# A change to a kernel

A Trainium2 kernel in raw Bass. Each change is traced through the code before it is run; then its result is given, and at the end why.

## The inputs

From the reference program:

~~~python
kernel_name = 'mk_prb_d1_jaxref_r4_b363d1'
_drawn_inputs = setup_inputs
def setup_inputs(seed: int=0):
    np.random.seed(seed)
    _w = jnp.asarray
    def _L0_attn_setup():
        import jax, jax.numpy as jnp
        import numpy as np
        BSZ, L, D, N = (2, 512, 256, 16)
        key = jax.random.key(seed)
        ks = jax.random.split(key, 6)
        x = jax.random.normal(ks[0], (BSZ, L, D), dtype=jnp.float32)
        A = -0.5 - 0.5 * jax.random.uniform(ks[1], (D, N), dtype=jnp.float32)
        s = 1.0 / np.sqrt(D)
        W_delta = jax.random.normal(ks[2], (D, D), dtype=jnp.float32) * s
        delta_bias = jnp.zeros((D,), dtype=jnp.float32)
        W_B = jax.random.normal(ks[3], (D * N, D), dtype=jnp.float32) * s
        W_C = jax.random.normal(ks[4], (D * N, D), dtype=jnp.float32) * s
        return {'x': x, 'A': A, 'W_delta': W_delta, 'delta_bias': delta_bias, 'W_B': W_B, 'W_C': W_C}
    _L0_attn_in = _L0_attn_setup()
    def _L0_ffn_setup():
        import jax, jax.numpy as jnp
        import numpy as np
        E = 8
        K = 2
        D = 256
        P = 1024
        key = jax.random.key(seed)
        ks = jax.random.split(key, 8)
        s = lambda fan_in: 1.0 / np.sqrt(fan_in)
        x = jax.random.normal(ks[0], (2, 512, D), dtype=jnp.float32)
        W1 = jax.random.normal(ks[1], (E, D, P), dtype=jnp.float32) * s(D)
        b1 = jax.random.normal(ks[2], (E, P), dtype=jnp.float32) * 0.01
        W2 = jax.random.normal(ks[3], (E, P, D), dtype=jnp.float32) * s(P)
        b2 = jax.random.normal(ks[4], (E, D), dtype=jnp.float32) * 0.01
        Wr = jax.random.normal(ks[5], (D, E), dtype=jnp.float32) * s(D)
        br = jax.random.normal(ks[6], (E,), dtype=jnp.float32) * 0.01
        return {'x': x, 'W1': W1, 'b1': b1, 'W2': W2, 'b2': b2, 'Wr': Wr, 'br': br}
    _L0_ffn_in = _L0_ffn_setup()
    _d = {'L0_attn_x': _L0_attn_in['x'], 'L0_attn_A': _L0_attn_in['A'], 'L0_attn_W_delta': _L0_attn_in['W_delta'], 'L0_attn_delta_bias': _L0_attn_in['delta_bias'], 'L0_attn_W_B': _L0_attn_in['W_B'], 'L0_attn_W_C': _L0_attn_in['W_C'], 'L0_ffn_W1': _L0_ffn_in['W1'], 'L0_ffn_b1': _L0_ffn_in['b1'], 'L0_ffn_W2': _L0_ffn_in['W2'], 'L0_ffn_b2': _L0_ffn_in['b2'], 'L0_ffn_Wr': _L0_ffn_in['Wr'], 'L0_ffn_br': _L0_ffn_in['br']}
    _x0 = _d['L0_attn_x']
    _d['L0_attn_x'] = jax.random.normal(jax.random.fold_in(jax.random.key(seed), 1), (2, 2048, 256), dtype=_x0.dtype)
    del _x0
    return _d
def setup_inputs(seed=0):
    import zlib
    import numpy as np
    out = dict(_drawn_inputs(seed))
    spreads = {'L0_attn_delta_bias': (0.0, 0.1)}
    factors = {'L0_ffn_b1': 38.052, 'L0_ffn_b2': 25.632, 'L0_ffn_br': 5.714}
    for name, (base, spread) in spreads.items():
        noise = np.random.default_rng([zlib.crc32(name.encode()), seed]).standard_normal(out[name].shape)
        drawn = base * np.exp(spread * noise) if base else spread * noise
        out[name] = jnp.asarray(drawn.astype(out[name].dtype))
    for name, factor in factors.items():
        out[name] = (out[name] * factor).astype(out[name].dtype)
    return out
~~~

## The kernel

This version passes the check below. Parts that the changes do not touch are left out, as marked.

~~~python
from contextlib import ExitStack
import concourse.bass as bass
import concourse.mybir as mybir
from concourse.alu_op_type import AluOpType as ALU
F32 = mybir.dt.float32
F16 = mybir.dt.float16
I32 = mybir.dt.int32
U32 = mybir.dt.uint32
ACT = mybir.ActivationFunctionType
AX = mybir.AxisListType
P = 128
B, L, D = 2, 2048, 256
T = B * L
N = 16
E = 8
F = 1024
KC = D // P
FC = F // P
NT = T // P
CH = 512
CT = CH // P
NCH = T // CH
RCH = L // CH
EPS = 1e-5
WSCALE = 64.0
BT = 256
BS = BT // P
NBLK = 2 * T // BT + E - 1
NSLOT = NBLK * BT
MAXB = T // BT
BIG = 3.0e38
TILES = KC * N
PIECE = 1024
NPIECE = 4
class Chain:
    def __init__(self, eng, sem):
        self.eng, self.sem, self.n = eng, sem, 0
# ... lines 38 to 44 left out
        for kc in range(KC):
# ... lines 46 to 51 left out
def softplus_parts(nc, act, keep, src, z_ready, z_count, chain, chain_at, taken, ln_done):
    act.wait_ge(z_ready, z_count)
    for hf in range(KC):
        bias = keep["dbias"][:, hf:hf + 1]
        nc.scalar.activation(keep["zt"][:, hf], src[hf][:], ACT.Abs, scale=1.0 / WSCALE, bias=bias).then_inc(chain, 1)
        ins = nc.scalar.activation(keep["rel"][:, hf], src[hf][:], ACT.Relu, scale=1.0 / WSCALE, bias=bias)
        if taken is not None:
            ins.then_inc(taken, 1)
    act.wait_ge(chain, chain_at + KC)
    nc.scalar.activation(keep["zt"][:], keep["zt"][:], ACT.Exp, scale=-1.0).then_inc(chain, 1)
    act.wait_ge(chain, chain_at + (KC + 1))
    nc.scalar.activation(keep["zt"][:], keep["zt"][:], ACT.Ln, bias=1.0).then_inc(ln_done, 1)
def prologue(nc, io, keep, banks, ctx):
    def sb(name, shape, dt):
        return ctx.enter_context(nc.sbuf_tensor(name, shape, dt))
    def sem(name):
        return ctx.enter_context(nc.semaphore(name))
    GN = 2
    GW = GN * D
    NG = N // GN
    stB, stC = (keep["yall"][:, m:m + 2].rearrange("p a b c -> p (a b c)").rearrange(
        "p (r c m) -> p r c m", r=2, c=KC) for m in (0, 2))
    xall = keep["xall"]
    xcur = sb("xcur", [P, 2, CT, D], F32)
    stWd = sb("stWd", [P, KC, D], F32)
    Wd = keep["Wd"]
# ... lines 78 to 82 left out
    rstd = sb("rstd", [P, NT], F32)
    va = sb("va", [P, NT], F32)
    vb = sb("vb", [P, NT], F32)
    ident = keep["ident"]
    ones = sb("ones", [P, P], F16)
    tri = sb("tri", [P, P], F16)
    rev = sb("rev", [P, E], F32)
# ... lines 90 to 93 left out
    zero = keep["yall"][:, NCH - 1, 0, 0:D]
# ... lines 95 to 97 left out
    XP = 4
    x_in = [sem(f"x_in{k}") for k in range(XP)]
    consts = sem("consts")
# ... lines 101 to 109 left out
    var_ready = sem("var_ready")
    std_ready = sem("std_ready")
    xn_ready = sem("xn_ready")
    xn_kept = sem("xn_kept")
    c_scaled = sem("c_scaled")
    xt_ready = sem("xt_ready")
    xt_hi = sem("xt_hi")
    xt_lo = sem("xt_lo")
    gap_ready = sem("gap_ready")
    gap_exp = sem("gap_exp")
    cnt_ready = sem("cnt_ready")
# ... lines 121 to 128 left out
    WB = keep["WB"][:].rearrange("p h c n d -> p h c (n d)")
    WC = keep["WC"][:].rearrange("p h c n d -> p h c (n d)")
    xT = keep["xT"]
    def router_sb(name):
        return sb(name, [P, NT, E], F32)
# ... lines 134 to 136 left out
    M = sb("M", [P, E, NT], F32)
    cs = sb("cs", [P, E, NT], F32)
    rowc = sb("rowc", [P, E], F16)
    before = sb("before", [P, E], F32)
# ... lines 141 to 146 left out
    ebf = sb("ebf", [P, NBLK], F32)
    def xt_at(part, kc, i, par, lo=0, n=CH):
        return xT[:, bass.ds(i * 2 + par, 1), part, kc, lo:lo + n].squeeze(1)
    block = ctx.enter_context(nc.Block())
    @block.sync
    def _(sp):
        for k in range(XP):
            tiles = slice(k * NT // XP, (k + 1) * NT // XP)
            sp.dma_start(xall[:, tiles, :], io["x_tok"][:, tiles, :]).then_inc(x_in[k], 16)
        sp.dma_start(stWd[:], io["WdT"].rearrange("(c p) m -> p c m", p=P)).then_inc(small_in, 16)
        sp.dma_start(stWr[:], io["Wr"].rearrange("(c p) m -> p c m", p=P)).then_inc(small_in, 16)
        sp.dma_start(brb[:], io["br"].partition_broadcast(P)).then_inc(small_in, 16)
        sp.dma_start(keep["A"][:], io["A"].rearrange("(h p) n -> p h n", p=P)).then_inc(small_in, 16)
        sp.dma_start(keep["dbias"][:], io["dbias"]).then_inc(small_in, 16)
        with sp.Fori(0, NG // 2) as i:
            for par in range(2):
                sp.wait_ge(b_lo, i * 2 + (par + 1))
                sp.wait_ge(c_lo, i * 2 + (par + 1))
                at = i * (2 * GW) + par * GW
                sp.dma_start(stB[:, par], wb_v[:, :, bass.ds(at, GW)]).then_inc(wgrp_in[par], 16)
                sp.dma_start(stC[:, par], wc_v[:, :, bass.ds(at, GW)]).then_inc(wgrp_in[par], 16)
        sp.wait_ge(zero_set, 1)
        sp.dma_start(io["xs"].rearrange("(p r) d -> p r d", p=P),
                     zero.unsqueeze(1).broadcast_to([P, NSLOT // P, D])).then_inc(keep["zeros_out"], 16)
    @block.gpsimd
    def _(pool):
        pool.sem_inc(c_lo, 2)
        nc.gpsimd.memset(zero, 0.0).then_inc(zero_set, 1)
        nc.gpsimd.memset(ident[:], 0.0)
        nc.gpsimd.memset(tri[:], 1.0)
        nc.gpsimd.memset(ones[:], 1.0)
        nc.gpsimd.memset(wscale[:], WSCALE)
        nc.gpsimd.memset(one_r[:], 1.0).then_inc(consts, 1)
        pool.wait_ge(consts, 1)
        nc.gpsimd.affine_select(out=ident[:], in_=ident[:], compare_op=ALU.not_equal, fill=1.0, base=0,
                                pattern=[[-1, P]], channel_multiplier=1)
        nc.gpsimd.affine_select(out=tri[:], in_=tri[:], compare_op=ALU.is_gt, fill=0.0, base=0,
                                pattern=[[1, P]], channel_multiplier=-1)
        nc.gpsimd.iota(rev[:], pattern=[[-1, E]], base=E, channel_multiplier=0,
                       allow_small_or_imprecise_dtypes=True)
        nc.gpsimd.iota(thr[:], pattern=[[BT, MAXB]], base=0, channel_multiplier=0,
                       allow_small_or_imprecise_dtypes=True)
        nc.gpsimd.iota(blk[:], pattern=[[1, NBLK]], base=0, channel_multiplier=0,
                       allow_small_or_imprecise_dtypes=True).then_inc(consts, 1)
        with pool.Fori(0, NG // 2) as i:
            for par in range(2):
                pool.wait_ge(c_hi, i * 2 + (par + 1))
                nc.gpsimd.tensor_tensor(stC[:, par], stC[:, par],
                                        wscale[:].unsqueeze(2).broadcast_to(list(stC[:, par].shape)),
                                        ALU.mult).then_inc(c_scaled, 1)
                pool.wait_ge(c_scaled, i * 2 + (par + 1))
                at = i * (2 * GW) + par * GW
                nc.gpsimd.tensor_tensor(WC[:, 1, :, bass.ds(at, GW)], stC[:, par], WC[:, 0, :, bass.ds(at, GW)],
                                        ALU.subtract).then_inc(c_lo, 1)
        pool.wait_ge(ln_ready, 1)
        nc.gpsimd.tensor_tensor(dcur[:, 0], rel[:, 0], zt[:, 0], ALU.add).then_inc(delta_ready, 1)
        pool.wait_ge(delta_ready, 1)
    @block.scalar
    def _(act):
        act.wait_ge(small_in, 80)
        nc.scalar.activation(stWd[:], stWd[:], ACT.Copy, scale=WSCALE).then_inc(act_chain, 1)
        nc.scalar.activation(stWr[:], stWr[:], ACT.Copy, scale=WSCALE).then_inc(act_chain, 1)
        act.wait_ge(act_chain, 2)
        nc.scalar.activation(Wd[:, 0], stWd[:], ACT.Copy).then_inc(wd_hi, 1)
        nc.scalar.activation(Wr[:, 0], stWr[:], ACT.Copy).then_inc(wd_hi, 1)
        act.wait_ge(var_ready, 1)
        nc.scalar.activation(va[:], vb[:], ACT.Sqrt).then_inc(std_ready, 1)
        def weight_group(i, par):
            at = i * (2 * GW) + par * GW
            act.wait_ge(wgrp_in[par], i * 32 + 32)
            nc.scalar.activation(WB[:, 0, :, bass.ds(at, GW)], stB[:, par], ACT.Copy, scale=WSCALE).then_inc(b_hi, 1)
            nc.scalar.activation(WC[:, 0, :, bass.ds(at, GW)], stC[:, par], ACT.Copy, scale=WSCALE).then_inc(c_hi, 1)
        with act.Fori(0, NCH // 2) as i:
            for par in range(2):
                weight_group(i, par)
                for kc in range(KC):
                    act.wait_ge(xt_ready, i * (2 * KC) + ((par + 2) * KC + kc + 1))
                    nc.scalar.activation(xt_at(0, kc, i, par), banks[par * KC + kc][:], ACT.Copy).then_inc(xt_hi, 1)
        softplus_parts(nc, act, keep, banks[4:6], z_ready, 1, z_chain, 0, None, ln_ready)
        act.wait_ge(gap_ready, 1)
        nc.scalar.activation(keep["w"][:, 1, :], keep["w"][:, 0, :], ACT.Exp).then_inc(gap_exp, 1)
    @block.vector
    def _(dve):
        v = nc.vector
        dve.sem_inc(xn_kept, 2)
        dve.sem_inc(b_lo, 2)
        dve.sem_inc(xt_lo, 2 * KC)
        for k in range(XP):
            dve.wait_ge(x_in[k], 16)
            with dve.Fori(k * NT // XP // 4, (k + 1) * NT // XP // 4) as i:
                for q in range(4):
                    one = bass.ds(i * 4 + q, 1)
                    v.bn_stats(stats[:, one, :].rearrange("p a b -> p (a b)"),
                               xall[:, one, :].rearrange("p a b -> p (a b)")).then_inc(stat_chain, 1)
        ch = Chain(dve, stat_chain)
        ch.n = NT
# ... lines 243 to 259 left out
        v.reciprocal(keep["rA"][:], keep["A"][:])
        v.tensor_tensor(Wd[:, 1], stWd[:], Wd[:, 0], ALU.subtract).then_inc(wd_lo, 1)
        v.tensor_tensor(Wr[:, 1], stWr[:], Wr[:, 0], ALU.subtract).then_inc(wd_lo, 1)
        with dve.Fori(0, NCH // 2) as i:
            for par in range(2):
                dve.wait_ge(xn_kept, i * 2 + (par + 1))
                dve.wait_ge(xt_ready, i * (2 * KC) + KC * (par + 1))
                for q in range(CT):
                    t = i * (2 * CT) + (par * CT + q)
                    ins = v.tensor_scalar(xcur[:, par, q, :], xall[:, bass.ds(t, 1), :].rearrange("p a b -> p (a b)"),
                                          mean[:, bass.ds(t, 1)], rstd[:, bass.ds(t, 1)],
                                          ALU.subtract, ALU.mult)
                ins.then_inc(xn_ready, 1)
                dve.wait_ge(xn_ready, i * 2 + (par + 1))
                v.tensor_scalar(xall[:, bass.ds(i * (2 * CT) + par * CT, CT), :], xcur[:, par], 1.0, None,
                                ALU.mult).then_inc(xn_kept, 1)
            for par in range(2):
                at = i * (2 * GW) + par * GW
                dve.wait_ge(b_hi, i * 2 + (par + 1))
                v.scalar_tensor_tensor(WB[:, 1, :, bass.ds(at, GW)], stB[:, par], WSCALE, WB[:, 0, :, bass.ds(at, GW)],
                                       ALU.mult, ALU.subtract).then_inc(b_lo, 1)
                for kc in range(KC):
                    dve.wait_ge(xt_hi, i * (2 * KC) + (par * KC + kc + 1))
                    v.tensor_tensor(xt_at(1, kc, i, par), banks[par * KC + kc][:], xt_at(0, kc, i, par),
                                    ALU.subtract).then_inc(xt_lo, 1)
        dve.wait_ge(sc_ready, NCH)
        dve.wait_ge(consts, 2)
        def per_token(ap):
            return ap.unsqueeze(2).broadcast_to([P, NT, E])
        def per_expert(ap):
            return ap.unsqueeze(1).broadcast_to([P, NT, E])
        sc_ps = banks[6][:, 0:NT * E].rearrange("p (i e) -> p i e", e=E)
# ... lines 292 to 333 left out
    @block.tensor
    def _(pe):
        mm = nc.tensor.matmul
        pe.sem_inc(xt_ready, 2 * KC)
        pe.wait_ge(consts, 2)
        pe.wait_ge(wd_lo, 2)
        with pe.Fori(0, NCH // 2) as i:
            for par in range(2):
                pe.wait_ge(xn_ready, i * 2 + par + 1)
                pe.wait_ge(xt_lo, i * (2 * KC) + KC * (par + 1))
                for kc in range(KC):
                    for q in range(CT):
                        ins = nc.tensor.transpose(banks[par * KC + kc][:, q * P:(q + 1) * P],
                                                  xcur[:, par, q, kc * P:(kc + 1) * P], ident[:])
                    ins.then_inc(xt_ready, 1)
            for par in range(2):
                at = i * (2 * CH) + par * CH
                pe.wait_ge(xt_lo, i * (2 * KC) + (par + 3) * KC)
                for q in range(CT):
                    n = 0
                    for kc in range(KC):
                        for a, b in ((0, 0), (0, 1), (1, 0), (1, 1)):
                            n += 1
                            ins = mm(banks[6][:, bass.ds(i * (2 * CT * E) + (par * CT + q) * E, E)],
                                     xt_at(a, kc, i, par, q * P, P), Wr[:, b, kc, :],
                                     start=(n == 1), stop=(n == 4 * KC))
                ins.then_inc(sc_ready, 1)
        project_z(nc, keep, banks[4:6], 0, z_ready)
        pe.wait_ge(cnt_ready, 1)
        mm(banks[7][:, 0:E], tri[:], rowc[:], start=True, stop=True)
        mm(banks[7][:, E:2 * E], ones[:], rowc[:], start=True, stop=True).then_inc(cnt_sum, 1)
def scan_phase(nc, io, keep, banks, ctx, row):
    split_weights, combine = row == 0, row == 1
    def sb(name, shape, dt):
        return ctx.enter_context(nc.sbuf_tensor(f"{name}_{row}", shape, dt))
    def sem(name):
        return ctx.enter_context(nc.semaphore(f"{name}_{row}"))
    AR = 4
# ... lines 372 to 396 left out
    U_CR, UX_CR, H_CR, HC_CR, ACC_CR, ST_CR, D_CR = 2, 1, AR, 2, 1, AR, 1
    ACCS = TILES - KC
    Z_AT, Z_LOG, D_NEXT, D_HERE = 3, 6, 20, 2
# ... lines 400 to 424 left out
    STEPS = 2 * CT
    def tile(s):
        return s // N, s % N
# ... lines 428 to 443 left out
    def add_x(eng, ops, c, g, last, done):
        eng.wait_ge(xres_in[g], c * 16 + 16)
        eng.wait_ge(o_step, group_at(c, g, last) * STEPS + 2 * STEPS)
        ops.tensor_tensor(ob[:, g], ob[:, g], xres[:, g], ALU.add).then_inc(done, 1)
    PIECES = E * NPIECE // RCH
    EPC = E // RCH
    STRIDE = 3
# ... lines 451 to 457 left out
    def _(sp):
        if split_weights:
            with sp.Fori(0, RCH) as c:
                for k in range(PIECES):
                    par = k % 2
                    ex = c * EPC + k // NPIECE
                    pc = k % NPIECE
                    sp.wait_ge(p_lo, c * PIECES + (k + 1))
                    if pc < KC:
                        src = io["W1"][bass.ds(ex, 1), pc * P:(pc + 1) * P, :].rearrange("a p f -> p (a f)")
                        sp.dma_start(wst[:, par, :], src).then_inc(piece_in[par], 16)
                    else:
                        fc = (pc - KC) * (FC // 2)
                        src = io["W2"][bass.ds(ex, 1), fc * P:(fc + FC // 2) * P, :]\
                            .rearrange("a (c p) d -> p (a c) d", p=P)
                        sp.dma_start(wst[:, par, :].rearrange("p (c d) -> p c d", d=D), src).then_inc(piece_in[par], 16)
                    if k >= 1:
                        store_piece(sp, c, k - 1)
                store_piece(sp, c, PIECES - 1)
            for par in range(2):
                sp.wait_ge(piece_out[par], (RCH * PIECES // 2 + 1) * 16)
        def body(c, last):
            order = (1, 0) if last else (0, 1)
            for g in order:
                sp.wait_ge(o_ready, c * 2 + (g + 1))
                sp.dma_start(xres[:, g], io["x_tok"][:, group_tiles(c, g, last), :]).then_inc(xres_in[g], 16)
            for g in order:
                if last and g == 0:
                    sp.wait_ge(closing_ready, 1)
                else:
                    sp.wait_ge(o_ready, group_at(c, g, last) + 3)
                sp.dma_start(io["out_tok"][:, group_tiles(c, g, last), :], ob[:, g]).then_inc(out_sent[g], 16)
        if combine:
            chunks(sp, body)
            for g in range(2):
                sp.wait_ge(out_sent[g], (RCH + 1) * 16)
    @block.scalar
    def _(act):
        act.sem_inc(state_saved, ST_CR)
        if split_weights:
            act.wait_ge(keep["zeros_out"], 16)
        act.sem_inc(z_taken, KC)
        def save_state(c, s):
            act.wait_ge(h_done, c * TILES + (s + 1 + H_CR))
            nc.scalar.activation(state[:, s:s + 1], hb[:, s % AR, CH - 1:CH], ACT.Copy).then_inc(state_saved, 1)
        def body(c, last):
            for s in range(TILES):
                hf, n = tile(s)
                if n == 0:
                    act.wait_ge(delta_done, c * 2 + (hf + 1))
                act.wait_ge(h_done, c * TILES + (s + 1))
                nc.scalar.activation(aexp[:, s % AR], dcur[:, hf, :], ACT.Exp,
                                     scale=A[:, hf, n:n + 1]).then_inc(a_ready, 1)
                if s >= 3:
                    save_state(c, s - 3)
                if s == Z_LOG and not last:
                    act.wait_ge(delta_done, c * 2 + 2)
                    softplus_parts(nc, act, keep, Ops, z_ready, c + 1, z_chain, c * (KC + 1), z_taken, ln_done)
                if split_weights and s % STRIDE == 1 and s // STRIDE < PIECES:
                    k = s // STRIDE
                    par = k % 2
                    act.wait_ge(piece_in[par], (c * (PIECES // 2) + (k // 2 + 1)) * 16)
                    nc.scalar.activation(wst[:, par, :], wst[:, par, :], ACT.Copy, scale=WSCALE).then_inc(p_scaled, 1)
                    act.wait_ge(piece_out[par], (c * (PIECES // 2) + (k // 2 + 1)) * 16)
                    act.wait_ge(p_scaled, c * PIECES + (k + 1))
                    nc.scalar.activation(whl[:, par, 0, :], wst[:, par, :], ACT.Copy).then_inc(p_hi, 1)
                if combine and s in (5, 19) and not (last and s == 5):
                    take_y(c, s // 19, last)
            for s in range(TILES - 3, TILES):
                save_state(c, s)
            if last:
                take_y(c, 0, last)
        def take_y(c, g, last):
            act.wait_ge(acc_done, (c + (1 if last and g == 0 else 0)) * ACCS + 1)
            act.wait_ge(turned, group_at(c, g, last) + 1)
            nc.scalar.activation(ycur[:, g], yall[:, bass.ds(group_chunk(c, g, last), 1)].squeeze(1), ACT.Copy,
                                 scale=1.0 / (WSCALE * WSCALE)).then_inc(ycur_done, 1)
        chunks(act, body)
    @block.gpsimd
    def _(pool):
        pool.sem_inc(ux_done, UX_CR)
        pool.sem_inc(delta_done, D_CR)
        if split_weights:
            pool.sem_inc(p_lo, 2)
            pool.sem_inc(piece_out[0], 16)
            pool.sem_inc(piece_out[1], 16)
            pool.wait_ge(keep["zeros_out"], 16)
        if combine:
            pool.sem_inc(out_sent[0], 16)
            pool.sem_inc(out_sent[1], 16)
            pool.sem_inc(o_ready, 2)
        def body(c, last, scatter=()):
            pool.wait_ge(ux_done, c * TILES + 1)
            nc.gpsimd.tensor_tensor(x32[:], chunk(xT, c)[:, 0], chunk(xT, c)[:, 1], ALU.add).then_inc(x32_done, 1)
            pool.wait_ge(x32_done, c + 1)
            if combine:
                pool.wait_ge(o_ready, c * 2 + 2)
                for g in range(2):
                    ins = nc.gpsimd.tensor_copy(sidx[:, g], keep["slot"][:, :, group_tiles(c, g, last)])
                ins.then_inc(idx_done, 1)
                pool.wait_ge(idx_done, c + 1)
            for s in range(TILES):
                hf, n = tile(s)
                pool.wait_ge(u_done, c * TILES + (s + 1 + U_CR))
                pool.wait_ge(h_done, c * TILES + (s + AR - 1))
                nc.gpsimd.tensor_tensor(uxb[:, s % 2], ub[:, s % 2], x32[:, hf], ALU.mult).then_inc(ux_done, 1)
                if s == D_HERE:
                    pool.wait_ge(a_ready, c * TILES + 1)
                    nc.gpsimd.tensor_tensor(dcur[:, 1], rel[:, 1], zt[:, 1], ALU.add).then_inc(delta_done, 1)
                if s == D_NEXT and not last:
                    pool.wait_ge(a_ready, c * TILES + N)
                    pool.wait_ge(ln_done, c + 1)
                    nc.gpsimd.tensor_tensor(dcur[:, 0], rel[:, 0], zt[:, 0], ALU.add).then_inc(delta_done, 1)
                if split_weights and s % STRIDE == 2 and s // STRIDE < PIECES:
                    k = s // STRIDE
                    par = k % 2
                    pool.wait_ge(p_hi, c * PIECES + (k + 1))
                    nc.gpsimd.tensor_tensor(whl[:, par, 1, :], wst[:, par, :], whl[:, par, 0, :],
                                            ALU.subtract).then_inc(p_lo, 1)
                for i, k in scatter[s // 2:s // 2 + 1] if s % 2 == 0 else ():
                    nc.gpsimd.indirect_dma_start(
                        out=io["xs"], out_offset=bass.IndirectOffsetOnAxis(keep["slot"][:, k, i:i + 1], 0),
                        in_=keep["xall"][:, i, :], in_offset=None).then_inc(keep["scattered"], 16)
                if combine and s == 19 and not last:
                    add_x(pool, nc.gpsimd, c, 0, last, o_ready)
                if combine and s == 31:
                    add_x(pool, nc.gpsimd, c, 1, last, o_ready)
                if combine and s < 4 * CT:
                    g, q, k = s // (2 * CT), s % (2 * CT) // 2, s % 2
                    nc.gpsimd.indirect_dma_start(
                        out=gat[:, g, q, k, :], out_offset=None, in_=io["ys"],
                        in_offset=bass.IndirectOffsetOnAxis(sidx[:, g, k, q:q + 1], 0)).then_inc(gathered[g], 16)
        if split_weights:
            todo = [(i, k) for i in range(NT) for k in range(2)]
            for c in range(RCH):
                body(c, False, todo[c * len(todo) // RCH:(c + 1) * len(todo) // RCH])
            pool.wait_ge(keep["scattered"], len(todo) * 16)
        else:
            chunks(pool, body)
# ... lines 597 to 670 left out
    def _(pe):
        mm = nc.tensor.matmul
        if combine:
            pe.sem_inc(turned, 2)
        def project(bank, W, c, s, done):
            hf, n = tile(s)
            k = 0
            for kc in range(KC):
                for a, b in ((0, 0), (0, 1), (1, 0)):
                    k += 1
                    ins = mm(bank[:], W[:, a, kc, n, hf * P:(hf + 1) * P], chunk(xT, c)[:, b, kc, :],
                             start=(k == 1), stop=(k == 3 * KC))
            ins.then_inc(done, 1)
        def project_c(c, s):
            pe.wait_ge(hc_done, c * TILES + (s + 1))
            project(Cps[s % 2], WC, c, s, C_ready)
        def turn(c, g, last):
            pe.wait_ge(ycur_done, group_at(c, g, last) + 1)
            pe.wait_ge(o_step, group_at(c, g, last) * STEPS + CT)
            pe.wait_ge(z_taken, (c + (0 if last else 1)) * KC + KC)
            for q in range(CT):
                for hf in range(KC):
                    col = q % 2 * D + hf * P
                    ins = nc.tensor.transpose(Ops[q // 2][:, col:col + P], ycur[:, g, hf, q * P:(q + 1) * P],
                                              keep["ident"][:])
            ins.then_inc(turned, 1)
        def body(c, last):
            for s in range(TILES):
                pe.wait_ge(u_done, c * TILES + (s + 1))
                project(Bps[s % 2], WB, c, s, B_ready)
                if s >= 1:
                    project_c(c, s - 1)
                if s == Z_AT and not last:
                    if combine:
                        pe.wait_ge(o_step, c * (2 * STEPS) + CT)
                    pe.wait_ge(z_taken, c * KC + KC)
                    project_z(nc, keep, Ops, c + (row * RCH + 1), z_ready)
                if combine and s == 8 and not last:
                    turn(c, 0, last)
                if combine and s == 21:
                    turn(c, 1, last)
            project_c(c, TILES - 1)
            if last:
                turn(c, 0, last)
        chunks(pe, body)
def expert_phase(nc, io, keep, banks, ctx):
    def sb(name, shape, dt):
        return ctx.enter_context(nc.sbuf_tensor(name, shape, dt))
    def sem(name):
        return ctx.enter_context(nc.semaphore(name))
# ... lines 721 to 723 left out
    w2 = sb("w2", [P, 2, 2, 2, FC // 2, D], F16)
    b1 = sb("b1", [P, 2, FC], F32)
    b2 = sb("b2", [P, 2, D], F32)
    xb = sb("xb", [P, 2, BS, D], F32)
    xbt = sb("xbt", [P, 2, 2, KC, BT], F16)
    h32 = sb("h32", [P, FC, BT], F32)
    yo = sb("yo", [P, 2, BS, D], F32)
    Hps, Tps, Yps = banks[0:4], banks[4:6], banks[6:8]
# ... lines 732 to 735 left out
    T_done = sem("T_done")
    H_done = sem("H_done")
    Y_done = sem("Y_done")
    xhi_done = sem("xhi_done")
    xlo_done = sem("xlo_done")
    gelu_done = sem("gelu_done")
    hhi_done = sem("hhi_done")
    hlo_done = sem("hlo_done")
    y_taken = sem("y_taken")
    PAIRS = FC // 2
# ... lines 746 to 749 left out
    def _(sp):
        def load_slots(b, par):
            sp.wait_ge(T_done, b + 1)
            sp.dma_start(xb[:, par], xs_v[:, bass.ds(b, 1)].rearrange("p b s d -> p (b s) d")).then_inc(xb_in[par], 16)
        def load_w1(b, par):
            ex = sp.value_load(keep["eblk"][0:1, bass.ds(b, 1)], min_val=0, max_val=E - 1)
            sp.wait_ge(H_done, b * PAIRS + PAIRS)
            sp.wait_ge(gelu_done, b * FC + FC)
            sp.dma_start(w1[:, par], io["wsplit"][bass.ds(ex, 1), :, 0:KC].rearrange("a p c h f -> p (a c) h f"))\
                .then_inc(w1_in[par], 16)
            sp.dma_start(b1[:, par], io["b1"][bass.ds(ex, 1)].rearrange("a p c -> p (a c)")).then_inc(w1_in[par], 16)
        def store(b, par):
            sp.wait_ge(y_taken, b + (1 + 2))
            sp.dma_start(ys_v[:, bass.ds(b, 1)].rearrange("p b s d -> p (b s) d"), yo[:, par]).then_inc(y_out[par], 16)
        sp.sem_inc(y_out[0], 16)
        sp.sem_inc(y_out[1], 16)
        sp.wait_ge(keep["scattered"], 2 * NT * 16)
        load_slots(0, 0)
        load_w1(0, 0)
        load_slots(1, 1)
        load_w1(1, 1)
        load_slots(2, 0)
        load_w1(2, 0)
        load_slots(3, 1)
        with sp.Fori(0, (NBLK - 5) // 2) as i:
            for m in range(2):
                load_w1(i * 2 + (m + 3), (m + 1) % 2)
                load_slots(i * 2 + (m + 4), m)
                store(i * 2 + m, m)
        load_w1(NBLK - 2, 1)
        load_slots(NBLK - 1, 0)
        store(NBLK - 5, 0)
        load_w1(NBLK - 1, 0)
        for b in range(NBLK - 4, NBLK):
            store(b, b % 2)
        sp.wait_ge(y_out[0], (NBLK // 2 + 2) * 16)
        sp.wait_ge(y_out[1], (NBLK // 2 + 1) * 16)
    @block.gpsimd
    def _(pool):
        def load(b, par):
            ex = pool.value_load(keep["eblk"][0:1, bass.ds(b, 1)], min_val=0, max_val=E - 1)
            pool.wait_ge(y_taken, b + 1)
            pool.dma_start(w2[:, par].rearrange("p c h f d -> p c h (f d)"),
                           io["wsplit"][bass.ds(ex, 1), :, KC:NPIECE].rearrange("a p c h f -> p (a c) h f"))\
                .then_inc(w2_in[par], 16)
            pool.dma_start(b2[:, par], io["b2"][bass.ds(ex, 1), :].broadcast_to([P, D])).then_inc(w2_in[par], 16)
        pool.wait_ge(w1_in[0], 32)
        with pool.Fori(0, NBLK // 2) as i:
            for par in range(2):
                load(i * 2 + par, par)
        load(NBLK - 1, 0)
    @block.tensor
    def _(pe):
        mm = nc.tensor.matmul
        pe.sem_inc(T_done, 2)
        pe.sem_inc(H_done, 2 * PAIRS)
        pe.sem_inc(Y_done, 2)
        def turn(b, par, half):
            pe.wait_ge(xb_in[par], half * 16 + 16)
            pe.wait_ge(xlo_done, b + 1)
            for kc in range(KC):
                for s in range(BS):
                    ins = nc.tensor.transpose(Tps[par][:, kc * BT + s * P:kc * BT + (s + 1) * P],
                                              xb[:, par, s, kc * P:(kc + 1) * P], keep["ident"][:])
            ins.then_inc(T_done, 1)
        def hidden(b, par, half):
            pe.wait_ge(xlo_done, b + 1 + 2)
            pe.wait_ge(w1_in[par], half * 32 + 32)
            for fc in range(FC):
                if fc % 2 == 0:
                    pe.wait_ge(gelu_done, b * FC + (FC + fc + 2))
                k = 0
                for kc in range(KC):
                    for a, c in ((0, 0), (0, 1), (1, 0)):
                        k += 1
                        ins = mm(Hps[fc // 2][:, fc % 2 * BT:(fc % 2 + 1) * BT], w1[:, par, kc, a, fc * P:(fc + 1) * P],
                                 xbt[:, par, c, kc, :], start=(k == 1), stop=(k == 3 * KC))
                if fc % 2 == 1:
                    ins.then_inc(H_done, 1)
        def down(b, par, half):
            pe.wait_ge(w2_in[par], half * 32 + 32)
            pe.wait_ge(y_taken, b + 1)
            pe.wait_ge(hlo_done, b * 2 + 2 + 4)
            for s in range(BS):
                k = 0
                for fc in range(FC):
                    for a, c in ((0, 0), (0, 1), (1, 0)):
                        k += 1
                        ins = mm(Yps[par][:, s * D:(s + 1) * D], hs[:, par, a, fc, s * P:(s + 1) * P],
                                 w2[:, par, fc // (FC // 2), c, fc % (FC // 2), :],
                                 start=(k == 1), stop=(k == 3 * FC))
            ins.then_inc(Y_done, 1)
        turn(0, 0, 0)
        hidden(0, 0, 0)
        turn(1, 1, 0)
        with pe.Fori(0, NBLK // 2 - 1) as i:
            hidden(i * 2 + 1, 1, i)
            turn(i * 2 + 2, 0, i + 1)
            down(i * 2, 0, i)
            hidden(i * 2 + 2, 0, i + 1)
            turn(i * 2 + 3, 1, i + 1)
            down(i * 2 + 1, 1, i)
        hidden(NBLK - 2, 1, NBLK // 2 - 1)
        turn(NBLK - 1, 0, NBLK // 2)
        down(NBLK - 3, 0, NBLK // 2 - 1)
        hidden(NBLK - 1, 0, NBLK // 2)
        down(NBLK - 2, 1, NBLK // 2 - 1)
        down(NBLK - 1, 0, NBLK // 2)
    @block.scalar
    def _(act):
        act.sem_inc(gelu_done, 2 * FC)
        def x_high(b, par):
            act.wait_ge(T_done, b + 1 + 2)
            act.wait_ge(H_done, b * PAIRS + PAIRS)
            nc.scalar.activation(xbt[:, par, 0].rearrange("p c s -> p (c s)"), Tps[par][:], ACT.Copy).then_inc(xhi_done, 1)
        def gelus(b, par, half):
            act.wait_ge(w1_in[par], half * 32 + 32)
            for fc in range(FC):
                if fc % 2 == 0:
                    act.wait_ge(H_done, b * PAIRS + (fc // 2 + 1 + 2 * PAIRS))
                if fc % (FC // 2) == 0:
                    act.wait_ge(hlo_done, b * 2 + (fc // (FC // 2) + 1 + 2))
                nc.scalar.activation(h32[:, fc, :], Hps[fc // 2][:, fc % 2 * BT:(fc % 2 + 1) * BT],
                                     ACT.Gelu_apprx_tanh, bias=b1[:, par, fc:fc + 1],
                                     scale=1.0 / WSCALE).then_inc(gelu_done, 1)
        x_high(0, 0)
        with act.Fori(0, NBLK // 2) as i:
            gelus(i * 2, 0, i)
            x_high(i * 2 + 1, 1)
            gelus(i * 2 + 1, 1, i)
            x_high(i * 2 + 2, 0)
        gelus(NBLK - 1, 0, NBLK // 2)
    @block.vector
    def _(dve):
        v = nc.vector
        dve.sem_inc(xlo_done, 2)
        dve.sem_inc(hlo_done, 4)
        dve.sem_inc(y_taken, 2)
        def x_low(b, par):
            dve.wait_ge(xhi_done, b + 1)
            v.tensor_tensor(xbt[:, par, 1].rearrange("p c s -> p (c s)"), Tps[par][:],
                            xbt[:, par, 0].rearrange("p c s -> p (c s)"), ALU.subtract).then_inc(xlo_done, 1)
        def split_h(b, par):
            dve.wait_ge(Y_done, b + 1)
            for q in range(2):
                fs = slice(q * (FC // 2), (q + 1) * (FC // 2))
                dve.wait_ge(gelu_done, b * FC + ((q + 1) * (FC // 2) + 2 * FC))
                v.tensor_copy(hs[:, par, 0, fs, :], h32[:, fs, :]).then_inc(hhi_done, 1)
                dve.wait_ge(hhi_done, b * 2 + (q + 1))
                v.tensor_tensor(hs[:, par, 1, fs, :], h32[:, fs, :], hs[:, par, 0, fs, :],
                                ALU.subtract).then_inc(hlo_done, 1)
        def take_y(b, par, half):
            dve.wait_ge(Y_done, b + 1 + 2)
            dve.wait_ge(y_out[par], half * 16 + 16)
            v.scalar_tensor_tensor(yo[:, par], Yps[par][:].rearrange("p (s d) -> p s d", d=D), 1.0 / WSCALE,
                                   b2[:, par].unsqueeze(1).broadcast_to([P, BS, D]), ALU.mult,
                                   ALU.add).then_inc(y_taken, 1)
        x_low(0, 0)
        split_h(0, 0)
        x_low(1, 1)
        with dve.Fori(0, NBLK // 2 - 1) as i:
            split_h(i * 2 + 1, 1)
            x_low(i * 2 + 2, 0)
            take_y(i * 2, 0, i)
            split_h(i * 2 + 2, 0)
            x_low(i * 2 + 3, 1)
            take_y(i * 2 + 1, 1, i)
        split_h(NBLK - 2, 1)
        x_low(NBLK - 1, 0)
        take_y(NBLK - 3, 0, NBLK // 2 - 1)
        split_h(NBLK - 1, 0)
        take_y(NBLK - 2, 1, NBLK // 2 - 1)
        take_y(NBLK - 1, 0, NBLK // 2)
def program(nc, io):
    io["xs"] = nc.dram_tensor("xs", [NSLOT, D], F32).ap()
    io["ys"] = nc.dram_tensor("ys", [NSLOT, D], F32).ap()
    io["wsplit"] = nc.dram_tensor("wsplit", [E, P, NPIECE, 2, PIECE], F16).ap()
    io["x_tok"] = io["x"].rearrange("b (i p) d -> p (b i) d", p=P)
    io["out_tok"] = io["out"].rearrange("b (i p) d -> p (b i) d", p=P)
    with ExitStack() as ctx:
        keep = {}
        def kp(name, shape, dt):
            keep[name] = ctx.enter_context(nc.sbuf_tensor(f"k_{name}", shape, dt))
# ... lines 933 to 941 left out
        kp("rA", [P, KC, N], F32)
        kp("dbias", [P, KC], F32)
        kp("ident", [P, P], F32)
        kp("w", [P, 2, NT], F32)
        kp("slot", [P, 2, NT], U32)
        kp("eblk", [P, NBLK], I32)
        keep["scattered"] = ctx.enter_context(nc.semaphore("scattered"))
        keep["zeros_out"] = ctx.enter_context(nc.semaphore("zeros_out"))
        banks = [ctx.enter_context(nc.psum_tensor(f"bank{i}", [P, 512], F32)) for i in range(8)]
        with ExitStack() as rows:
            keep["xall"] = rows.enter_context(nc.sbuf_tensor("xall", [P, NT, D], F32))
            with ExitStack() as c1:
                prologue(nc, io, keep, banks, c1)
            with ExitStack() as c1:
# ... lines 956 to 960 left out
def kernel(**inputs):
# ... lines 962 to 981 left out
    io = {k: nc.dram_tensor(f"in_{k}", v.shape, mybir.dt.from_np(v.dtype), kind="ExternalInput").ap()
          for k, v in arrays.items()}
    io["out"] = nc.dram_tensor("out", (B, L, D), F32, kind="ExternalOutput").ap()
# ... lines 985 to 988 left out
~~~

## The check

Each version is built for the chip and then run in the instruction-level simulator with its race detector on. The run must end, and the outputs must be finite and agree with the reference within bounds. A version can fail by a data race, a semaphore race, a deadlock, NaN or inf, wrong values, a read of memory that it has not written, or a refusal by the build. The simulator fills memory that was never written with NaN and refuses most reads of bytes that still belong to an earlier tile.

## Change 1, to the kernel above

~~~diff
--- before.py
+++ after.py
@@ -71,7 +71,8 @@
     NG = N // GN
     stB, stC = (keep["yall"][:, m:m + 2].rearrange("p a b c -> p (a b c)").rearrange(
         "p (r c m) -> p r c m", r=2, c=KC) for m in (0, 2))
-    xall = keep["xall"]
+    rows = keep["rows"]
+    xall = keep["x"]
     xcur = sb("xcur", [P, 2, CT, D], F32)
     stWd = sb("stWd", [P, KC, D], F32)
     Wd = keep["Wd"]
@@ -83,7 +84,7 @@
     rstd = sb("rstd", [P, NT], F32)
     va = sb("va", [P, NT], F32)
     vb = sb("vb", [P, NT], F32)
-    ident = keep["ident"]
+    ident, ident16 = keep["ident"], keep["ident16"]
     ones = sb("ones", [P, P], F16)
     tri = sb("tri", [P, P], F16)
     rev = sb("rev", [P, E], F32)
@@ -110,11 +111,11 @@
     var_ready = sem("var_ready")
     std_ready = sem("std_ready")
     xn_ready = sem("xn_ready")
-    xn_kept = sem("xn_kept")
+    row_hi = sem("row_hi")
+    row_lo = sem("row_lo")
     c_scaled = sem("c_scaled")
     xt_ready = sem("xt_ready")
-    xt_hi = sem("xt_hi")
-    xt_lo = sem("xt_lo")
+    xt_done = [sem("xt_done_act"), sem("xt_done_dve")]
     gap_ready = sem("gap_ready")
     gap_exp = sem("gap_exp")
     cnt_ready = sem("cnt_ready")
@@ -147,6 +148,10 @@
     ebf = sb("ebf", [P, NBLK], F32)
     def xt_at(part, kc, i, par, lo=0, n=CH):
         return xT[:, bass.ds(i * 2 + par, 1), part, kc, lo:lo + n].squeeze(1)
+    def row_at(part, i, par):
+        return rows[:, bass.ds(i * (2 * CT) + par * CT, CT), part, :]
+    def turned_parts(par, kc):
+        return banks[par * KC + kc][:].bitcast(F16).rearrange("p (b t) -> p b t", b=2)
     block = ctx.enter_context(nc.Block())
     @block.sync
     def _(sp):
@@ -167,7 +172,7 @@
                 sp.dma_start(stC[:, par], wc_v[:, :, bass.ds(at, GW)]).then_inc(wgrp_in[par], 16)
         sp.wait_ge(zero_set, 1)
         sp.dma_start(io["xs"].rearrange("(p r) d -> p r d", p=P),
-                     zero.unsqueeze(1).broadcast_to([P, NSLOT // P, D])).then_inc(keep["zeros_out"], 16)
+                     zero.bitcast(F16).unsqueeze(1).broadcast_to([P, NSLOT // P, 2 * D])).then_inc(keep["zeros_out"], 16)
     @block.gpsimd
     def _(pool):
         pool.sem_inc(c_lo, 2)
@@ -188,6 +193,7 @@
                        allow_small_or_imprecise_dtypes=True)
         nc.gpsimd.iota(blk[:], pattern=[[1, NBLK]], base=0, channel_multiplier=0,
                        allow_small_or_imprecise_dtypes=True).then_inc(consts, 1)
+        nc.gpsimd.tensor_copy(ident16[:], ident[:]).then_inc(consts, 1)
         with pool.Fori(0, NG // 2) as i:
             for par in range(2):
                 pool.wait_ge(c_hi, i * 2 + (par + 1))
@@ -216,21 +222,25 @@
             act.wait_ge(wgrp_in[par], i * 32 + 32)
             nc.scalar.activation(WB[:, 0, :, bass.ds(at, GW)], stB[:, par], ACT.Copy, scale=WSCALE).then_inc(b_hi, 1)
             nc.scalar.activation(WC[:, 0, :, bass.ds(at, GW)], stC[:, par], ACT.Copy, scale=WSCALE).then_inc(c_hi, 1)
+        act.sem_inc(xt_done[0], 2)
         with act.Fori(0, NCH // 2) as i:
             for par in range(2):
+                act.wait_ge(xn_ready, i * 2 + (par + 1))
+                nc.scalar.activation(row_at(0, i, par), xcur[:, par], ACT.Copy).then_inc(row_hi, 1)
+            for par in range(2):
                 weight_group(i, par)
-                for kc in range(KC):
-                    act.wait_ge(xt_ready, i * (2 * KC) + ((par + 2) * KC + kc + 1))
-                    nc.scalar.activation(xt_at(0, kc, i, par), banks[par * KC + kc][:], ACT.Copy).then_inc(xt_hi, 1)
+            for par in range(2):
+                act.wait_ge(xt_ready, i * (2 * KC) + (par * KC + 1))
+                nc.scalar.activation(xt_at(slice(0, 2), 0, i, par), turned_parts(par, 0), ACT.Copy).then_inc(xt_done[0], 1)
         softplus_parts(nc, act, keep, banks[4:6], z_ready, 1, z_chain, 0, None, ln_ready)
         act.wait_ge(gap_ready, 1)
         nc.scalar.activation(keep["w"][:, 1, :], keep["w"][:, 0, :], ACT.Exp).then_inc(gap_exp, 1)
     @block.vector
     def _(dve):
         v = nc.vector
-        dve.sem_inc(xn_kept, 2)
+        dve.sem_inc(row_lo, 2)
         dve.sem_inc(b_lo, 2)
-        dve.sem_inc(xt_lo, 2 * KC)
+        dve.sem_inc(xt_done[1], 2)
         for k in range(XP):
             dve.wait_ge(x_in[k], 16)
             with dve.Fori(k * NT // XP // 4, (k + 1) * NT // XP // 4) as i:
@@ -262,26 +272,25 @@
         v.tensor_tensor(Wr[:, 1], stWr[:], Wr[:, 0], ALU.subtract).then_inc(wd_lo, 1)
         with dve.Fori(0, NCH // 2) as i:
             for par in range(2):
-                dve.wait_ge(xn_kept, i * 2 + (par + 1))
-                dve.wait_ge(xt_ready, i * (2 * KC) + KC * (par + 1))
+                dve.wait_ge(row_lo, i * 2 + (par + 1))
                 for q in range(CT):
                     t = i * (2 * CT) + (par * CT + q)
                     ins = v.tensor_scalar(xcur[:, par, q, :], xall[:, bass.ds(t, 1), :].rearrange("p a b -> p (a b)"),
                                           mean[:, bass.ds(t, 1)], rstd[:, bass.ds(t, 1)],
                                           ALU.subtract, ALU.mult)
                 ins.then_inc(xn_ready, 1)
-                dve.wait_ge(xn_ready, i * 2 + (par + 1))
-                v.tensor_scalar(xall[:, bass.ds(i * (2 * CT) + par * CT, CT), :], xcur[:, par], 1.0, None,
-                                ALU.mult).then_inc(xn_kept, 1)
+            for par in range(2):
+                dve.wait_ge(row_hi, i * 2 + (par + 1))
+                v.tensor_tensor(row_at(1, i, par), xcur[:, par], row_at(0, i, par), ALU.subtract).then_inc(row_lo, 1)
             for par in range(2):
                 at = i * (2 * GW) + par * GW
                 dve.wait_ge(b_hi, i * 2 + (par + 1))
                 v.scalar_tensor_tensor(WB[:, 1, :, bass.ds(at, GW)], stB[:, par], WSCALE, WB[:, 0, :, bass.ds(at, GW)],
                                        ALU.mult, ALU.subtract).then_inc(b_lo, 1)
-                for kc in range(KC):
-                    dve.wait_ge(xt_hi, i * (2 * KC) + (par * KC + kc + 1))
-                    v.tensor_tensor(xt_at(1, kc, i, par), banks[par * KC + kc][:], xt_at(0, kc, i, par),
-                                    ALU.subtract).then_inc(xt_lo, 1)
+            for par in range(2):
+                dve.wait_ge(xt_ready, i * (2 * KC) + (par * KC + 2))
+                v.tensor_scalar(xt_at(slice(0, 2), 1, i, par), turned_parts(par, 1), 1.0, None,
+                                ALU.mult).then_inc(xt_done[1], 1)
         dve.wait_ge(sc_ready, NCH)
         dve.wait_ge(consts, 2)
         def per_token(ap):
@@ -334,21 +343,23 @@
     @block.tensor
     def _(pe):
         mm = nc.tensor.matmul
-        pe.sem_inc(xt_ready, 2 * KC)
-        pe.wait_ge(consts, 2)
+        pe.wait_ge(consts, 3)
         pe.wait_ge(wd_lo, 2)
         with pe.Fori(0, NCH // 2) as i:
             for par in range(2):
-                pe.wait_ge(xn_ready, i * 2 + par + 1)
-                pe.wait_ge(xt_lo, i * (2 * KC) + KC * (par + 1))
+                pe.wait_ge(row_lo, i * 2 + (par + 1 + 2))
+                for done in xt_done:
+                    pe.wait_ge(done, i * 2 + (par + 1))
                 for kc in range(KC):
-                    for q in range(CT):
-                        ins = nc.tensor.transpose(banks[par * KC + kc][:, q * P:(q + 1) * P],
-                                                  xcur[:, par, q, kc * P:(kc + 1) * P], ident[:])
+                    for b in range(2):
+                        for q in range(CT):
+                            t = bass.ds(i * (2 * CT) + (par * CT + q), 1)
+                            ins = nc.tensor.transpose(turned_parts(par, kc)[:, b, q * P:(q + 1) * P],
+                                                      rows[:, t, b, kc * P:(kc + 1) * P].squeeze(1), ident16[:])
                     ins.then_inc(xt_ready, 1)
             for par in range(2):
-                at = i * (2 * CH) + par * CH
-                pe.wait_ge(xt_lo, i * (2 * KC) + (par + 3) * KC)
+                for done in xt_done:
+                    pe.wait_ge(done, i * 2 + (par + 1 + 2))
                 for q in range(CT):
                     n = 0
                     for kc in range(KC):
@@ -577,7 +588,7 @@
                 for i, k in scatter[s // 2:s // 2 + 1] if s % 2 == 0 else ():
                     nc.gpsimd.indirect_dma_start(
                         out=io["xs"], out_offset=bass.IndirectOffsetOnAxis(keep["slot"][:, k, i:i + 1], 0),
-                        in_=keep["xall"][:, i, :], in_offset=None).then_inc(keep["scattered"], 16)
+                        in_=keep["rows"][:, i].rearrange("p a d -> p (a d)"), in_offset=None).then_inc(keep["scattered"], 16)
                 if combine and s == 19 and not last:
                     add_x(pool, nc.gpsimd, c, 0, last, o_ready)
                 if combine and s == 31:
@@ -724,7 +735,7 @@
     w2 = sb("w2", [P, 2, 2, 2, FC // 2, D], F16)
     b1 = sb("b1", [P, 2, FC], F32)
     b2 = sb("b2", [P, 2, D], F32)
-    xb = sb("xb", [P, 2, BS, D], F32)
+    xb = sb("xb", [P, 2, BS, 2 * D], F16)
     xbt = sb("xbt", [P, 2, 2, KC, BT], F16)
     h32 = sb("h32", [P, FC, BT], F32)
     yo = sb("yo", [P, 2, BS, D], F32)
@@ -736,8 +747,7 @@
     T_done = sem("T_done")
     H_done = sem("H_done")
     Y_done = sem("Y_done")
-    xhi_done = sem("xhi_done")
-    xlo_done = sem("xlo_done")
+    xbt_done = sem("xbt_done")
     gelu_done = sem("gelu_done")
     hhi_done = sem("hhi_done")
     hlo_done = sem("hlo_done")
@@ -806,14 +816,15 @@
         pe.sem_inc(Y_done, 2)
         def turn(b, par, half):
             pe.wait_ge(xb_in[par], half * 16 + 16)
-            pe.wait_ge(xlo_done, b + 1)
-            for kc in range(KC):
-                for s in range(BS):
-                    ins = nc.tensor.transpose(Tps[par][:, kc * BT + s * P:kc * BT + (s + 1) * P],
-                                              xb[:, par, s, kc * P:(kc + 1) * P], keep["ident"][:])
+            pe.wait_ge(xbt_done, b + 1)
+            for a in range(2):
+                for kc in range(KC):
+                    for s in range(BS):
+                        ins = nc.tensor.transpose(Tps[par][:].bitcast(F16)[:, bass.ds(((a * KC + kc) * BS + s) * P, P)],
+                                                  xb[:, par, s, bass.ds((a * KC + kc) * P, P)], keep["ident16"][:])
             ins.then_inc(T_done, 1)
         def hidden(b, par, half):
-            pe.wait_ge(xlo_done, b + 1 + 2)
+            pe.wait_ge(xbt_done, b + 1 + 2)
             pe.wait_ge(w1_in[par], half * 32 + 32)
             for fc in range(FC):
                 if fc % 2 == 0:
@@ -858,10 +869,12 @@
     @block.scalar
     def _(act):
         act.sem_inc(gelu_done, 2 * FC)
-        def x_high(b, par):
+        act.sem_inc(xbt_done, 2)
+        def take_x(b, par):
             act.wait_ge(T_done, b + 1 + 2)
             act.wait_ge(H_done, b * PAIRS + PAIRS)
-            nc.scalar.activation(xbt[:, par, 0].rearrange("p c s -> p (c s)"), Tps[par][:], ACT.Copy).then_inc(xhi_done, 1)
+            nc.scalar.activation(xbt[:, par].rearrange("p a c s -> p (a c s)"), Tps[par][:].bitcast(F16),
+                                 ACT.Copy).then_inc(xbt_done, 1)
         def gelus(b, par, half):
             act.wait_ge(w1_in[par], half * 32 + 32)
             for fc in range(FC):
@@ -872,23 +885,18 @@
                 nc.scalar.activation(h32[:, fc, :], Hps[fc // 2][:, fc % 2 * BT:(fc % 2 + 1) * BT],
                                      ACT.Gelu_apprx_tanh, bias=b1[:, par, fc:fc + 1],
                                      scale=1.0 / WSCALE).then_inc(gelu_done, 1)
-        x_high(0, 0)
+        take_x(0, 0)
         with act.Fori(0, NBLK // 2) as i:
             gelus(i * 2, 0, i)
-            x_high(i * 2 + 1, 1)
+            take_x(i * 2 + 1, 1)
             gelus(i * 2 + 1, 1, i)
-            x_high(i * 2 + 2, 0)
+            take_x(i * 2 + 2, 0)
         gelus(NBLK - 1, 0, NBLK // 2)
     @block.vector
     def _(dve):
         v = nc.vector
-        dve.sem_inc(xlo_done, 2)
         dve.sem_inc(hlo_done, 4)
         dve.sem_inc(y_taken, 2)
-        def x_low(b, par):
-            dve.wait_ge(xhi_done, b + 1)
-            v.tensor_tensor(xbt[:, par, 1].rearrange("p c s -> p (c s)"), Tps[par][:],
-                            xbt[:, par, 0].rearrange("p c s -> p (c s)"), ALU.subtract).then_inc(xlo_done, 1)
         def split_h(b, par):
             dve.wait_ge(Y_done, b + 1)
             for q in range(2):
@@ -904,24 +912,19 @@
             v.scalar_tensor_tensor(yo[:, par], Yps[par][:].rearrange("p (s d) -> p s d", d=D), 1.0 / WSCALE,
                                    b2[:, par].unsqueeze(1).broadcast_to([P, BS, D]), ALU.mult,
                                    ALU.add).then_inc(y_taken, 1)
-        x_low(0, 0)
         split_h(0, 0)
-        x_low(1, 1)
         with dve.Fori(0, NBLK // 2 - 1) as i:
             split_h(i * 2 + 1, 1)
-            x_low(i * 2 + 2, 0)
             take_y(i * 2, 0, i)
             split_h(i * 2 + 2, 0)
-            x_low(i * 2 + 3, 1)
             take_y(i * 2 + 1, 1, i)
         split_h(NBLK - 2, 1)
-        x_low(NBLK - 1, 0)
         take_y(NBLK - 3, 0, NBLK // 2 - 1)
         split_h(NBLK - 1, 0)
         take_y(NBLK - 2, 1, NBLK // 2 - 1)
         take_y(NBLK - 1, 0, NBLK // 2)
 def program(nc, io):
-    io["xs"] = nc.dram_tensor("xs", [NSLOT, D], F32).ap()
+    io["xs"] = nc.dram_tensor("xs", [NSLOT, 2 * D], F16).ap()
     io["ys"] = nc.dram_tensor("ys", [NSLOT, D], F32).ap()
     io["wsplit"] = nc.dram_tensor("wsplit", [E, P, NPIECE, 2, PIECE], F16).ap()
     io["x_tok"] = io["x"].rearrange("b (i p) d -> p (b i) d", p=P)
@@ -942,14 +945,16 @@
         kp("rA", [P, KC, N], F32)
         kp("dbias", [P, KC], F32)
         kp("ident", [P, P], F32)
+        kp("ident16", [P, P], F16)
         kp("w", [P, 2, NT], F32)
         kp("slot", [P, 2, NT], U32)
         kp("eblk", [P, NBLK], I32)
         keep["scattered"] = ctx.enter_context(nc.semaphore("scattered"))
         keep["zeros_out"] = ctx.enter_context(nc.semaphore("zeros_out"))
         banks = [ctx.enter_context(nc.psum_tensor(f"bank{i}", [P, 512], F32)) for i in range(8)]
-        with ExitStack() as rows:
-            keep["xall"] = rows.enter_context(nc.sbuf_tensor("xall", [P, NT, D], F32))
+        with ExitStack() as rows_ctx:
+            keep["x"] = rows_ctx.enter_context(nc.sbuf_tensor("xrows", [P, NT, D], F32))
+            keep["rows"] = keep["x"][:].bitcast(F16).rearrange("p t (a d) -> p t a d", a=2)
             with ExitStack() as c1:
                 prologue(nc, io, keep, banks, c1)
             with ExitStack() as c1:
~~~

### Trace

1. The hunks in order.
   - Prologue head: `xall = keep["x"]`, plus `rows`, an F16 view of the same bytes; `ident16` is added.
   - Semaphores: `xn_kept`, `xt_hi`, `xt_lo` go; `row_hi`, `row_lo`, `xt_done[0..1]` come.
   - Helpers `row_at` and `turned_parts` (a bank seen as [P, 2, 512] F16).
   - SP: the zero fill of `xs` as F16.
   - Pool: `tensor_copy(ident16[:], ident[:])` with a third `consts` increment.
   - ACT: writes the high half of rows; copies banks 0 and 2 to `xT`.
   - DVE: writes the low half of rows; copies banks 1 and 3.
   - PE: F16 transposes from `rows`; `xt_ready` loses its credit.
   - Scan: the scatter sends `keep["rows"]`.
   - Expert: `xb` is F16; `xbt_done` replaces two semaphores; `take_x` replaces `x_high` and `x_low`.
   - Program: `xs` is [NSLOT, 512] F16; `ident16` is allocated; `rows` is a bitcast of `xrows`.

2. Do rows fit over `xall`? One token row is 256 F32 = 1024 bytes = 512 F16, split `(a d)` into two halves of 512 bytes. ACT overwrites tiles with `row_at(0, i, par)` after `act.wait_ge(xn_ready, i * 2 + (par + 1))`. For i=0, par=0 that is 1, set by the last of four DVE reads of tiles 0..3. DVE may then be reading tiles 4..7 for par 1, which are other bytes. The `bn_stats` reads precede these on DVE. The overwrite is ordered by `xn_ready`.

3. Low half: DVE waits `row_hi` i*2+par+1, which ACT raised after waiting on `xn_ready`. DVE's own `xcur` write is therefore complete before DVE reads it, by way of ACT. Reuse of `xcur[:, par]` waits `row_lo` i*2+par+1 over a credit of 2: i=1, par=0 needs 3, the low write of i=0, par=0. That write had also waited for ACT's read. The last values are `row_hi` 8 and `row_lo` 10; PE's last wait is 3*2+1+1+2 = 10. The removed wait on `xt_ready` protected `xcur` from PE, which no longer reads it.

4. `xt_ready` counts from 0, four per trip: par 0 gives 1 and 2, par 1 gives 3 and 4. ACT waits 4i+1 and 4i+3, DVE 4i+2 and 4i+4. Trip 2 gives 9, 11 and 10, 12, and the last trip ends at 16. Each `xt_done` has credit 2; PE waits 2i+par+1 before the transposes and 2i+par+3 before scoring, ending at 10 of 10. ACT reads bank 0 while PE fills bank 1, then banks 2 and 3: no two engines share a bank.

5. Can this loop hang? ACT does both row copies, then both weight groups, then the bank copies. Row copies need only DVE's `xcur`. Weight groups need SP loads, which need `b_lo` and `c_lo` from the preceding trip. DVE's `b_hi` wait needs ACT's groups, and PE needs `row_lo`, which DVE raises before that wait. Every edge points backwards in each program, so no cycle appears.

6. Are the transposes legal? Input, identity and output are F16. Output starts lie at 1024*b + 256*q bytes with 128 elements at unit step. The Trainium skill's PSUM page says a 2-byte transpose writes pairs as 4-byte words and places each correctly where runs are even and start on 4 bytes; these do. ACT and DVE only read PSUM as F16, and their output is SBUF. Shapes are [P, 2, 512] on both sides.

7. Who writes `ident16` before PE reads it? Pool's copy, and PE waits `consts` 3, the copy's increment. That closes the reader's side.

8. Who orders the copy's read of `ident`? Pool's stream is: memsets with `consts` 1, `pool.wait_ge(consts, 1)`, `affine_select(out=ident[:], in_=ident[:], ...)` without an increment, the select on `tri`, `iota` on `rev`, `thr`, and `blk` with `consts` 2, then `nc.gpsimd.tensor_copy(ident16[:], ident[:]).then_inc(consts, 1)`. No `wait_ge(consts, 2)` stands between the select and the copy. The only Pool wait so far is for 1, which covers the memsets and not the select.

9. Does program order on Pool suffice? The skill's GPSIMD page says completion does not hold back the next Pool instruction; it describes stale reads where a different core wrote the partitions. Here each core would handle its own 16 partitions, so silicon might return the right bytes. The check, however, asks for an ordering of the two accesses. The kernel supplies such a wait for same-engine dependencies on Pool: `consts` 1 between memset and select, `c_scaled` between the scale and the subtract, `x32_done` and `idx_done` in the scan. Five queue places separate select from copy, but no semaphore event lies in between. A write and a read of the 64 KiB of `ident` therefore stand without a completion edge.

10. Could another edge close it transitively? Pool's next wait, `c_hi`, comes after the copy. No other engine signals Pool before it. The question in step 8 stays open and becomes the finding.

11. Remaining: the zero fill. `zero` is [P, 256] F32, 512 as F16, broadcast to 78 rows per partition: the same bytes, and zero bits are zero in F16. The scatter sends [P, 512] F16 to rows of 512 F16, after the prologue's block ends.

12. Expert: `Tps` as F16 has 1024 columns; the last index is ((1*2+1)*2+1)*128 = 896, ending at 1024. The order (a, kc, s) matches `xbt[:, par]` flattened `p a c s`. `xb` columns (a*KC+kc)*128 match the `(a d)` layout.

13. `xbt_done` has credit 2: `turn(b)` waits b+1, the take of b-2; `hidden(b)` waits b+3, the take of b. `take_x(b)` waits `T_done` b+3 and `H_done` 4b+4, which frees `xbt` from `hidden(b-2)`. For b=38: 41, 41, 156 against a credit of 8 plus 4*37 = 156 for hidden 0..36. ACT's order, gelus(0), take_x(1), then PE's hidden(1), holds together without DVE's part. Values equal the old split, since the high part is the same rounding and the low the same difference.

14. `bass.ds` slices with plain integers, the new 256 bytes of `ident16` and the unchanged byte size of `xb` raise nothing. Left-out lines may name old symbols, but no printed line does.

15. Weighing: data layout, counts and banks all close. The one open access is Pool's copy of `ident`, unordered with the select that produced it, present on every schedule and early in the run. The forecast is a data race on `ident`, with the remaining doubt whether in-order Pool issue is counted as an order.

Verdict before the run: it fails with a data race (chance of passing: 27 in 100).

### Result

The version failed with a data race.

~~~text
RaceCondition: Single-core race (core 0)
READ(k_ident) without proper synchronization with prior op WRITE(k_ident) which is Pool instruction #12, but this READ is only synchronized with Pool instructions through #10.
Prior Instruction I-102 :  PL TensorScalarAffineSelect out=[dt.float32@k_ident_set:[[128, 128], [1, 128]]] in=[R[Pool_val_1065353216_103], dt.float32@k_ident_set:[[128, 128], [1, 128]]] base=0 pattern=[[-1, 128]] channel_multiplier=1 compare_op=AluOpType.not_equal fill_value=nan 
Current Instruction I-109 :  PL TensorCopy out=[dt.float16@k_ident16_set:[[128, 128], [1, 128]]] in=[dt.float32@k_ident_set:[[128, 128], [1, 128]]]  update:S[consts]++1
~~~

## Trying a fix

Steps 8 and 9 found this fault: the READ of `k_ident` by I-109, the copy to `ident16`, is synchronized only through Pool #10, while the select I-102 is #12. A repair must make Pool wait for `consts` 2, which the later `blk` iota raises.

~~~diff
--- before.py
+++ after.py
@@ -194,4 +194,5 @@
         nc.gpsimd.iota(blk[:], pattern=[[1, NBLK]], base=0, channel_multiplier=0,
                        allow_small_or_imprecise_dtypes=True).then_inc(consts, 1)
+        pool.wait_ge(consts, 2)
         nc.gpsimd.tensor_copy(ident16[:], ident[:]).then_inc(consts, 1)
         with pool.Fori(0, NG // 2) as i:
~~~

The `blk` iota follows the select on Pool and raises `consts` to 2; PE already took that count as covering `ident` in the passing version. The wait therefore covers the select, needs no other engine, and leaves PE's count of 3 intact. It also orders the third increment after the first two. The remaining risk is a second fault in the new row, transpose or expert code, which this early race would have hidden. Chance of passing: 84 in 100.

The patched version passed the check.

The pass confirms that the missing wait was the fault and that no second one hid behind it for the check; the patched version was not run on a chip. The patch cures the fault for the check and keeps the whole change. The cause's "must make Pool wait for `consts` 2" is too strict: waiting on an increment attached to the select would also do.

## Why change 1 failed

The rule comes from the message: a Pool read of what an earlier Pool instruction wrote needs that write's completion to be ordered before it by a wait on Pool, direct or by way of another engine, or by an explicit drain of Pool, and issue order on Pool does not count.

Before the change no printed Pool instruction read `ident` after the select, and PE's `pe.wait_ge(consts, 2)` protected PE's own reads.

The operands of the select and of the copy start at partition 0 and span 128. By the Trainium skill's GPSIMD page each core therefore rereads its own 16 partitions, and it starts the copy only after it has finished its share of the select.

On a chip. Only the checker objects to this; by the code and the pages no harm to the result on a chip follows (not run).

The trace in hindsight. The forecast of the trace was right. Step 8 decided it, and step 10 rightly excluded a transitive edge. A clause of step 9 is false: it says that "no semaphore event lies in between", but the `blk` iota's increment of `consts`, which step 8 lists, lies between the select and the copy; what is missing is a Pool wait on it. The conclusion of step 9 stands.

Recounted: 39 blocks and 78 rows a partition, `row_lo` ending at 10, `xt_ready` at 16, 156 for `H_done` at block 38. The result settles the doubt in step 15: in-order Pool issue is not taken as an order. The pass of the patched version shows that the checker found nothing against the layout, bank and count arguments of the other steps. The trace named no second fault, and none showed.

To carry over. When a change adds a Pool instruction that reads what an earlier Pool instruction wrote, check that a Pool wait or an explicit drain of Pool stands between them, the wait either on the increment of the writer or of a later Pool compute instruction or on another engine's increment that is itself ordered after such a one; an increment that only another engine waits for does not order Pool unless Pool then waits for that engine.
